# A change to a kernel

A Trainium2 kernel in raw Bass. Each change is traced through the code before it is run; then its result is given, and at the end why.

## The inputs

From the reference program:

~~~python
kernel_name = 'mk_decoder_postln_d1_seqx_r8_08af9e'
~~~

The reference program's inputs, by name, type and shape:

~~~text
x: float32 [2, 256, 512]
ctx_4096: float32 [2, 512, 512]
L0_attn_A_log: float32 [512, 16]
L0_attn_D: float32 [512]
L0_attn_x_proj_w: float32 [48, 512]
L0_attn_dt_proj_w: float32 [512, 16]
L0_attn_dt_proj_b: float32 [512]
L0_xattn_Wq: float32 [512, 4096]
L0_xattn_Wk: float32 [512, 1024]
L0_xattn_Wv: float32 [512, 1024]
L0_xattn_Wo: float32 [4096, 512]
L0_xattn_q_norm_w: float32 [128]
L0_xattn_k_norm_w: float32 [128]
L0_ffn_W_gate: float32 [512, 8]
L0_ffn_b_gate: float32 [8]
L0_ffn_W_e: float32 [8, 512, 512]
L0_ffn_b_e: float32 [8, 512]
~~~

## The kernel

This version passes the check below. Parts that the changes do not touch are left out, as marked.

~~~python
import concourse.bass as bass
from concourse import mybir
from contextlib import ExitStack
fp32 = mybir.dt.float32
fp16 = mybir.dt.float16
u32 = mybir.dt.uint32
ALU = mybir.AluOpType
ACT = mybir.ActivationFunctionType
AX = mybir.AxisListType
P = 128
NB, SX, SC, DM = 2, 256, 512, 512
NT = NB * SX
TT = NT // P
CT = NB * SC // P
HC = DM // P
NS, DTR = 16, 16
NCH = 4
NPC = NS // NCH
KVH, HD, GRP = 8, 128, 4
KX = SX
KL = SC + SX
KT = KL // P
SLOTS = GRP * TT
# ... lines 24 to 30 stand in the diff
    ctx = ExitStack()
    with ctx:
        def sb(name, shape, dt=fp32):
            return ctx.enter_context(nc.sbuf_tensor(name, shape, dt))
        def sem(name):
            return ctx.enter_context(nc.semaphore(name))
        class Arena:
            def __init__(self, name, kbytes):
                self.t, self.at, self.size = sb(name, [P, kbytes * 256]), 0, kbytes * 256
            def view(self, words, dt=fp32):
                v = self.t[:, self.at:self.at + words]
                self.at += words
                assert self.at <= self.size, (self.at, self.size)
                return v if dt == fp32 else v.bitcast(dt)
            def again(self):
                self.at = 0
        kTc = [sb(f"kTc_{s}", [P, KVH, NB * SC], fp16) for s in ("hi", "lo")]
        Vc = [sb(f"Vc_{s}", [P, CT, KVH * HD], fp16) for s in ("hi", "lo")]
        x1 = sb("x1", [P, TT, DM])
        ident = sb("ident", [P, P])
        ones = sb("ones", [P, 1])
        half = sb("half", [P, 8])
        dtb_s = sb("dtb_s", [P, HC])
        dsk_s = sb("dsk_s", [P, HC])
# ... lines 55 to 62 stand in the diff
        mx = sb("mx", [P, SLOTS])
        negb = sb("negb", [P, SLOTS])
        lsum = sb("lsum", [P, SLOTS])
# ... lines 66 to 68 left out
        wg_s = sb("wg_s", [P, HC, NE])
        bg_s = sb("bg_s", [P, NE])
        iot = sb("iot", [P, NE])
        RA = Arena("RA", 48)
        pc = [RA.view(PIECES * 256, fp16).rearrange("p (k n) -> p k n", k=PIECES) for _ in range(2)]
        RA.again()
        q = [RA.view(GRP * NT // 2, fp16).rearrange("p (h n) -> p h n", h=GRP) for _ in range(2)]
        sqq = RA.view(NT)
        pt = [[RA.view(KL // 2, fp16).rearrange("p (k n) -> p k n", k=KT) for _ in range(2)] for _ in range(2)]
        oT = [RA.view(GRP * NT // 2, fp16).rearrange("p (h n) -> p h n", h=GRP) for _ in range(2)]
# ... lines 79 to 102 stand in the diff
        xh = [RB.view(HC * NT // 2, fp16).rearrange("p (c t) -> p c t", c=HC) for _ in range(2)]
        wA = [RB.view(HC * DM // 2, fp16).rearrange("p (c n) -> p c n", c=HC) for _ in range(2)]
        wA_f = RB.view(HC * DM).rearrange("p (c n) -> p c n", c=HC)
        wB = [RB.view(HC * DM // 2, fp16).rearrange("p (c n) -> p c n", c=HC) for _ in range(2)]
# ... lines 107 to 130 stand in the diff
            "o_hi", "o_lo", "wo_mm", "wo_add", "q_mm", "q_hi", "q_sq", "q_lo", "ss_mm", "ss_read", "cq_done",
            "lg_mm", "lg_b", "lg_top", "lg_ix", "lg_f", "lg_eq", "lg_w", "f_mm", "z_done", "relu_done", "acc_done",
# ... lines 133 to 171 stand in the diff
            sp.dma_start(be_s, be.partition_broadcast(P)).then_inc(S["ld_be"], 16)
            with sp.Fori(1, KVH + NE // 2) as i:
                sp.wait_ge(S["a_split"], i)
                sp.dma_start(wA_f, wa[i]).then_inc(S["a_ld"], 16)
                sp.wait_ge(S["b_split"], i)
                sp.dma_start(wB_f, wb[i]).then_inc(S["b_ld"], 16)
            for t in range(TT):
                sp.wait_ge(S["ln_x"], 2 * TT + t + 1)
                sp.dma_start(out[t], x1[:, t, :]).then_inc(S["o_dma"], 16)
            sp.wait_ge(S["o_dma"], 16 * TT)
        @block.gpsimd
        def _(pool):
            pool.memset(ident[:, :], 0.0).then_inc(S["const_ready"], 1)
# ... lines 185 to 188 left out
            pool.memset(half[:, :], -0.5).then_inc(S["const_ready"], 1)
            for e in range(NE):
                pool.memset(iot[:, e:e + 1], float(e)).then_inc(S["const_ready"], 1)
            def waited():
                pool.sem_inc(S["pool_waited"], 1)
            def hi_lo(src, hi, lo, s_hi, n, s_lo):
# ... lines 195 to 225 stand in the diff
                f, w, ld, h, sp_ = ((wA_f, wA, "a_ld", "a_hi", "a_split"), (wB_f, wB, "b_ld", "b_hi", "b_split"))[s]
                if c == 0:
                    pool.wait_ge(S[ld], 16 * i + 16)
                    waited()
                pool.tensor_scalar(w[0][:, c, :], f[:, c, :], 1.0, 1.0, ALU.mult, ALU.mult).then_inc(S[h], 1)
                pool.wait_ge(S[h], 4 * i + c + 1)
                last = pool.tensor_tensor(w[1][:, c, :], f[:, c, :], w[0][:, c, :], ALU.subtract)
                if c == HC - 1:
                    last.then_inc(S[sp_], 1)
            def ln_rstd(k):
                pool.wait_ge(S["ln_mv"], TT * (k + 1))
                pool.tensor_scalar(rstd[:, :], mv[:, :, 1], LN_EPS, 1.0, ALU.add, ALU.mult).then_inc(S["ln_eps"], 1)
# ... lines 238 to 250 stand in the diff
                pool.tensor_tensor(cq[:, h, :], ssq[:, h, :], half[:, 0:TT], ALU.pow).then_inc(S["cq_done"], 1)
            for h in range(GRP - 1):
# ... lines 253 to 282 left out
            pool.wait_ge(S["wo_mm"], 4 * KVH)
            for c in range(HC):
                w_piece(1, KVH, c)
            with pool.Fori(1, NE // 2) as k:
                for c in range(HC):
                    w_piece(0, KVH + k, c, (S["f_mm"], 8 * k - 4) if c == 0 else None)
                for c in range(HC):
                    w_piece(1, KVH + k, c, (S["f_mm"], 8 * k) if c == 0 else None)
# ... lines 291 to 356 stand in the diff
                for blk in range(2):
                    k_square(j, blk)
# ... lines 359 to 361 left out
            def q_evac(g, h, first=False):
                n = 4 * g + h
                act.wait_ge(S["q_mm"], n + 1)
                act.activation(q[0][:, h, :], PG[:, :], ACT.Copy).then_inc(S["q_hi"], 1)
                if not (first and h == 0):
                    act.wait_ge(S["ss_mm"], n)
                act.activation(sqq, PG[:, :], ACT.Square).then_inc(S["q_sq"], 1)
            def slot(g, s, first=False, final=False):
# ... lines 370 to 380 left out
                act.activation(Pb[s % 4], PS[s % 2][:, 0:KL], ACT.Exp, scale=cq[:, h, t:t + 1],
                               bias=negb[:, s:s + 1], accum_out=lsum[:, s:s + 1]).then_inc(S["exp_done"], 1)
# ... lines 383 to 400 left out
            for s in range(3):
# ... lines 402 to 407 left out
                else:
                    act.wait_ge(S["pv_done"], n - 2)
                    act.activation(oT[0][:, 3, :], PO[:, :], ACT.Copy).then_inc(S["o_hi"], 1)
# ... lines 411 to 422 left out
            with act.Fori(1, NE // 2) as ep:
                for u in range(2):
                    for t in range(TT):
# ... lines 426 to 433 stand in the diff
            def step(ins):
# ... lines 435 to 514 stand in the diff
                for t in range(TT):
                    dve.wait_ge(S["ln_st"], TT * k + t + 1)
# ... lines 517 to 519 left out
                for t in range(TT):
                    dve.tensor_scalar(x1[:, t, :], x1[:, t, :], mv[:, t, 0:1], rstd[:, t:t + 1],
                                      ALU.subtract, ALU.mult).then_inc(S["ln_x"], 1)
            def xT_low(k):
# ... lines 524 to 538 stand in the diff
                    v_low(j, blk, *[Vx[w][:, t, 512 * blk:512 * blk + 512] for w in range(2)])
                    k_low(j, blk, *kd[blk])
            def q_low(g, h):
                dve.wait_ge(S["q_hi"], 4 * g + h + 1)
                dve.wait_ge(S["q_sq"], 4 * g + h + 1)
                dve.tensor_tensor(q[1][:, h, :], PG[:, :], q[0][:, h, :], ALU.subtract).then_inc(S["q_lo"], 1)
            def ss_evac(g, h):
                dve.wait_ge(S["ss_mm"], 4 * g + h + 1)
                dve.tensor_scalar(ssq[:, h, :], PG[:, 0:TT], HD * RMS_EPS, None, ALU.add).then_inc(S["ss_read"], 1)
            def pt_low(n, s):
                dve.wait_ge(S["pt_hi"], n - 1)
                dve.tensor_tensor(pt[s % 2][1], PTT[:, 0:KL].rearrange("p (k n) -> p k n", k=KT), pt[s % 2][0],
                                  ALU.subtract).then_inc(S["pt_lo"], 1)
            def o_low(n, h):
                dve.wait_ge(S["o_hi"], n)
                dve.tensor_tensor(oT[1][:, h, :], PO[:, :], oT[0][:, h, :], ALU.subtract).then_inc(S["o_lo"], 1)
# ... lines 555 to 601 left out
            for t in range(TT):
                wo_add(KVH - 1, t)
            dve.wait_ge(S["wo_add"], 4 * KVH)
# ... lines 605 to 611 stand in the diff
                    .then_inc(S["lg_b"], 1)
            for t in range(TT):
# ... lines 614 to 629 left out
            def bias(ep, u, t, first=False):
# ... lines 631 to 654 left out
            norm(2)
# ... lines 656 to 720 stand in the diff
                        if c == 0:
# ... lines 722 to 728 stand in the diff
                j = t + CT
                def srcx(a, c):
                    return xh[a][:, c, bass.ts(t, P)]
# ... lines 732 to 737 left out
            def q_job(g, h):
# ... lines 739 to 741 left out
                for w, a in PASS:
                    for c in range(HC):
                        last = pe.matmul(PG[:, :], wA[w][:, c, h * HD:(h + 1) * HD], xh[a][:, c, :],
# ... lines 745 to 747 left out
            def ss_job(g, h):
                pe.wait_ge(S["q_sq"], 4 * g + h + 1)
                pe.wait_ge(S["q_lo"], 4 * g + h + 1)
                for t in range(TT):
                    last = pe.matmul(PG[:, t:t + 1], sqq[:, t * P:(t + 1) * P], ones[:, :], start=True, stop=True)
                last.then_inc(S["ss_mm"], 1)
            def wo_job(g, t):
# ... lines 755 to 758 left out
                for a, w in PASS:
                    for h in range(GRP):
                        last = pe.matmul(PG[:, :], oT[a][:, h, t * P:(t + 1) * P], wB[w][:, h, :],
# ... lines 762 to 785 left out
            def values(g, s, n, first):
# ... lines 787 to 793 left out
                for w, a in PASS:
                    for k in range(KT):
                        v = Vc[w][:, b * 4 + k, bass.ts(g, HD)] if k < 4 else Vx[w][:, b * 2 + k - 4, bass.ts(g, HD)]
                        last = pe.matmul(PO[:, t * P:(t + 1) * P], v, pt[(s - 3) % 2][a][:, k, :],
# ... lines 798 to 800 left out
            def slot(g, s, first=False, final=False):
# ... lines 802 to 815 left out
                if not final:
                    if s in (9, 11, 13, 15):
# ... lines 818 to 824 left out
                            pe.wait_ge(S["ss_read"], 4 * g + 4 + h)
# ... lines 826 to 832 stand in the diff
                    pe.wait_ge(S["ss_read"], h)
# ... lines 834 to 848 left out
            for t in range(TT):
                pe.wait_ge(S["wo_add"], 4 * (KVH - 1) + t)
# ... lines 851 to 857 stand in the diff
                                     start=(c == 0), stop=(c == HC - 1))
                last.then_inc(S["lg_mm"], 1)
            pe.wait_ge(S["lg_b"], TT)
            pe.wait_ge(S["xT_lo"], 2 * HC)
            def expert(ep, u, first=False):
                pe.wait_ge(S[("a_split", "b_split")[u]], KVH + 1 + ep)
                w = (wA, wB)[u]
                for t in range(TT):
# ... lines 866 to 868 left out
                    for a, l in PASS:
                        for c in range(HC):
                            last = pe.matmul(fbank[t], xh[a][:, c, t * P:(t + 1) * P], w[l][:, c, :],
# ... lines 872 to 879 left out
def flat(a):
    return a.rearrange("p c t -> p (c t)")
def kernel(x, ctx_4096, L0_attn_A_log, L0_attn_D, L0_attn_x_proj_w, L0_attn_dt_proj_w, L0_attn_dt_proj_b,
# ... lines 883 to 889 left out
    def chunked(w, cols):
        w = a(w)
        return w.reshape(HC, P, -1, cols).transpose(2, 1, 0, 3)
    wk, wv = chunked(L0_xattn_Wk, DM), chunked(L0_xattn_Wv, DM)
    ctx_t = a(ctx_4096).reshape(CT, P, HC, P).transpose(0, 3, 2, 1)
    pieces = np.concatenate([wk.transpose(0, 2, 1, 3).reshape(8, P, DM), ctx_t.reshape(CT, P, DM),
                             wv.transpose(0, 2, 1, 3).reshape(8, P, DM)])
    wq = chunked(L0_xattn_Wq, GRP * HD)
    wo = a(L0_xattn_Wo).reshape(KVH, GRP, HD, DM).transpose(0, 2, 1, 3)
    we = a(L0_ffn_W_e).reshape(NE, HC, P, DM).transpose(0, 2, 1, 3)
    arrays = {
        "xT": a(x).reshape(NT, DM).T,
# ... lines 902 to 917 left out
    args = {k: nc.dram_tensor(k, v.shape, mybir.dt.from_np(v.dtype), kind="ExternalInput").ap() for k, v in arrays.items()}
    args["scratch"] = nc.dram_tensor("scratch", (2 * NS, NT), fp32).ap()
    args["out"] = nc.dram_tensor("out", (TT, P, DM), fp32, kind="ExternalOutput").ap()
# ... lines 921 to 923 left out
~~~

## The check

Each version is built for the chip and then run in the instruction-level simulator with its race detector on. The run must end, and the outputs must be finite and agree with the reference within bounds. A version can fail by a data race, a semaphore race, a deadlock, NaN or inf, wrong values, a read of memory that it has not written, or a refusal by the build. The simulator fills memory that was never written with NaN and refuses most reads of bytes that still belong to an earlier tile.

## Change 1, to the kernel above

~~~diff
--- before.py
+++ after.py
@@ -24,7 +24,8 @@
 NE = 8
 RMS_EPS, LN_EPS = 1e-6, 1e-5
 PIECES = 8 + CT + 8
-PC_K, PC_C, PC_V = 0, 8, 16
+PC_K, PC_V = 0, 12
+PC_C = (8, 16)
 SLOT_LD = 4
 def decoder_layer(nc, xT, pieces, wx, wdt, dtb, alog, dskip, qnw, knw, wa, wb,
                   wg, bg, be, scratch, out):
@@ -55,8 +56,9 @@
         A_s = sb("A_s", [P, HC * NS])
         qkw = sb("qkw", [P, 1])
         knw_s = sb("knw_s", [P, 1])
-        ssk = sb("ssk", [P, 2, 4])
-        rk = sb("rk", [P, 2, 4])
+        xd = sb("xd", [P, SX])
+        ssk = sb("ssk", [P, KVH])
+        rk = sb("rk", [P, KVH])
         lnst = sb("lnst", [P, TT, 6])
         mv = sb("mv", [P, TT, 2])
         rstd = sb("rstd", [P, TT])
@@ -79,24 +81,23 @@
         be_s = RA.view(NE * DM).rearrange("p (e n) -> p e n", e=NE)
         zb = [RA.view(DM) for _ in range(2)]
         rb = [RA.view(DM) for _ in range(2)]
-        RB = Arena("RB", 86)
+        RB = Arena("RB", 84)
         Bb = RB.view(NS * SX).rearrange("p (n t) -> p n t", n=NS)
         Cb = RB.view(NS * SX).rearrange("p (n t) -> p n t", n=NS)
         xT_s = RB.view(HC * NT).rearrange("p (c t) -> p c t", c=HC)
         dA = [RB.view(NPC * SX) for _ in range(2)]
         W = [RB.view(NPC * SX) for _ in range(NCH)]
         stg = [RB.view(DM) for _ in range(SLOT_LD)]
-        dt_s = RB.view(HC * NT).rearrange("p (c t) -> p c t", c=HC)
-        kn = RB.view(DM)
-        ksq = RB.view(DM)
-        u_s = RB.view(SX)
-        yt = RB.view(SX)
-        wdt_s, xp_s, wx_s = kn, ksq, yt[:, 0:HC * 48].rearrange("p (c r) -> p c r", c=HC)
+        dt_s = RB.view(NB * HC * SX).rearrange("p (j t) -> p j t", j=NB * HC)
+        kn = [RB.view(DM) for _ in range(2)]
+        u_s = Vc[1][:, CT - 1, 0:512].bitcast(fp32)
+        wdt_s, xp_s, wx_s = kn[0], kn[1], u_s[:, 0:HC * 48].rearrange("p (c r) -> p c r", c=HC)
         dA_all = RB.t[:, 2 * NS * SX + HC * NT:2 * NS * SX + HC * NT + 2 * NPC * SX]
-        W_all = RB.t[:, 2 * NS * SX + HC * NT + 2 * NPC * SX:2 * NS * SX + HC * NT + 2 * NPC * SX + NCH * NPC * SX]
-        sp_e = dA_all[:, 0:HC * NT].rearrange("p (c t) -> p c t", c=HC)
-        sp_l = W_all[:, 0:HC * NT].rearrange("p (c t) -> p c t", c=HC)
-        sp_u = W_all[:, HC * NT:2 * HC * NT].rearrange("p (c t) -> p c t", c=HC)
+        x1_all = x1[:, :, :].rearrange("p t n -> p (t n)")
+        HW = HC * SX
+        sp_e = [dA_all[:, 0:HW], x1_all[:, 0:HW]]
+        sp_l = [dA_all[:, HW:2 * HW], x1_all[:, HW:2 * HW]]
+        sp_u = [Vc[0][:, 4 + 2 * b:6 + 2 * b, :].rearrange("p k n -> p (k n)").bitcast(fp32) for b in range(NB)]
         RB.again()
         kTx = [RB.view(KVH * NT // 2, fp16).rearrange("p (h n) -> p h n", h=KVH) for _ in range(2)]
         Vx = [RB.view(TT * 512, fp16).rearrange("p (k n) -> p k n", k=TT) for _ in range(2)]
@@ -107,24 +108,28 @@
         wB_f = RB.view(HC * DM).rearrange("p (c n) -> p c n", c=HC)
         Pb_at = RB.at
         Pb = [RB.view(KL) for _ in range(4)]
+        RB.at = Pb_at
+        x2T = RB.view(HC * NT).rearrange("p (c t) -> p c t", c=HC)
         lgt, top, wsel, wtmp = (RB.view(TT * NE).rearrange("p (t e) -> p t e", t=TT) for _ in range(4))
         tix = RB.view(TT * NE, u32).rearrange("p (t e) -> p t e", t=TT)
         tixf = RB.view(TT * 2).rearrange("p (t e) -> p t e", t=TT)
-        x2T = RB.t[:, Pb_at:Pb_at + HC * NT].rearrange("p (c t) -> p c t", c=HC)
         def pb(name, banks):
             return ctx.enter_context(nc.psum_tensor(name, [P, banks * 512], fp32))
         PS = [pb("PS0", 2), pb("PS1", 2)]
         PTT, PO, PG = pb("PTT", 2), pb("PO", 1), pb("PG", 1)
-        kvp = [PS[0][:, 0:512], PS[0][:, 512:1024]]
-        ktp, yp, rp = PS[1][:, 0:512], PS[1][:, 512:768], PTT[:, 0:256]
+        kvp = [PS[0][:, 0:512], PS[0][:, 512:1024], PO[:, :], PG[:, :]]
+        ktp = [PS[1][:, 0:512], PS[1][:, 512:1024]]
+        yp = PTT[:, :].rearrange("p (t n) -> p t n", t=2)[:, :, 0:P]
+        dtp = [[PTT[:, c * SX:(c + 1) * SX] for c in range(HC)],
+               [PS[1][:, 512:768], PS[1][:, 768:1024], PG[:, 0:SX], PG[:, SX:2 * SX]]]
         four = [PO[:, :], PG[:, :], PTT[:, 0:512], PTT[:, 512:1024]]
         fbank = [PS[0][:, 0:512], PS[0][:, 512:1024], PS[1][:, 0:512], PS[1][:, 512:1024]]
         S = {n: sem(n) for n in (
             "ld_x", "ld_small", "ld_be", "const_ready", "xp_mm", "xp_sb", "bc_out", "dtl_mm", "sp_abs",
             "sp_exp", "sp_ln", "sp_v", "A_exp", "A_ready", "qkw_ready", "split_v", "split_p", "dt_ready",
             "split_hi_v", "split_hi_p",
-            "zero_ready", "u_ready", "dA_ready", "dBx_ready", "h_ready", "g_ready", "y_mm", "y_add", "y_ready",
-            "r_tr", "r_ev", "kv_mm", "k_sq", "k_ss", "rk_tmp", "k_r", "k_n", "k_tr", "k_hi", "k_lo", "v_hi", "v_lo",
+            "zero_ready", "xd_ready", "u_ready", "dA_ready", "dBx_ready", "h_ready", "g_ready", "pair_added", "y_mm",
+            "r_ev", "kv_mm", "k_sq", "rk_tmp", "k_r", "k_n", "k_tr", "k_hi", "k_lo", "v_hi", "v_lo",
             "ln_st", "ln_mv", "ln_eps", "ln_rstd", "ln_x", "xT_tr", "xT_hi", "xT_lo", "xT_f",
             "a_ld", "a_hi", "a_split", "b_ld", "b_hi", "b_split",
             "s_mm", "mx_done", "negb_done", "exp_done", "rl_done", "norm_done", "t_done", "pt_hi", "pt_lo", "pv_done",
@@ -133,39 +138,27 @@
             "o_dma", "pool_waited")}
         pc_ld = [sem(f"pc_ld{k}") for k in range(SLOT_LD)]
         bc_ld = [sem(f"bc_ld{c}") for c in range(NCH)]
-        N_SMALL = 10
+        N_SMALL = 9
         block = ctx.enter_context(nc.Block())
+        def bc_chunk(eng, b, c):
+            for dst, row in ((Bb, 0), (Cb, NS)):
+                src = scratch[row + c * NPC:row + (c + 1) * NPC, b * SX:(b + 1) * SX]
+                eng.dma_start(dst[:, c * NPC:(c + 1) * NPC, :], src.partition_broadcast(P)).then_inc(bc_ld[c], 16)
         @block.sync
         def _(sp):
             sp.dma_start(xT_s, xT.rearrange("(c p) t -> p c t", p=P)).then_inc(S["ld_x"], 16)
-            small = [(wx_s, wx.rearrange("(c p) r -> p c r", p=P)), (wdt_s[0:DTR, :], wdt), (dtb_s[:, :], dtb),
-                     (A_s[:, :], alog), (dsk_s[:, :], dskip), (qkw[:, :], qnw), (knw_s[:, :], knw)]
-            for dst, src in small:
-                sp.dma_start(dst, src).then_inc(S["ld_small"], 16)
             def piece(i, k):
                 sp.dma_start(stg[k], pieces[i * SLOT_LD + k, :, :]).then_inc(pc_ld[k], 16)
-            def bc(b):
-                for c in range(NCH):
-                    if b:
-                        sp.wait_ge(S["g_ready"], HC * NCH * b - NCH + c + 1)
-                    for dst, row in ((Bb, 0), (Cb, NS)):
-                        src = scratch[row + c * NPC:row + (c + 1) * NPC, b * SX:(b + 1) * SX]
-                        sp.dma_start(dst[:, c * NPC:(c + 1) * NPC, :], src.partition_broadcast(P)).then_inc(bc_ld[c], 16)
             for k in range(SLOT_LD):
                 piece(0, k)
-            sp.wait_ge(S["xp_sb"], 1)
-            sp.dma_start(scratch, xp_s[DTR:DTR + 2 * NS, :]).then_inc(S["bc_out"], 16)
-            sp.wait_ge(S["bc_out"], 16)
-            bc(0)
             with sp.Fori(1, PIECES // SLOT_LD) as i:
                 for k in range(SLOT_LD):
                     sp.wait_ge(S["split_v"] if k < 2 else S["split_p"], 2 * i - 1 + k % 2)
                     piece(i, k)
-            sp.dma_start(wg_s[:, :, :], wg.rearrange("(c p) e -> p c e", p=P)).then_inc(S["ld_small"], 16)
-            sp.dma_start(bg_s[:, :], bg.partition_broadcast(P)).then_inc(S["ld_small"], 16)
-            bc(1)
-            sp.wait_ge(S["r_ev"], NB * HC)
-            sp.wait_ge(S["y_ready"], NB * HC)
+            for c in range(NCH):
+                sp.wait_ge(S["g_ready"], HC * NCH - NCH + c + 1)
+                bc_chunk(sp, 1, c)
+            sp.wait_ge(S["r_ev"], NB * HC + 1)
             sp.dma_start(wA_f, wa[0]).then_inc(S["a_ld"], 16)
             sp.dma_start(wB_f, wb[0]).then_inc(S["b_ld"], 16)
             sp.wait_ge(S["kv_mm"], 4 * (CT + TT))
@@ -195,31 +188,49 @@
                 pool.tensor_scalar(hi, src, 1.0, 1.0, ALU.mult, ALU.mult).then_inc(s_hi, 1)
                 pool.wait_ge(s_hi, n + 1)
                 pool.tensor_tensor(lo, src, hi, ALU.subtract).then_inc(s_lo, 1)
-            for i in range(PIECES // SLOT_LD):
+            def split(i):
                 for k in (2, 3):
                     pool.wait_ge(pc_ld[k], 16 * i + 16)
                     hi_lo(stg[k], pc[0][:, i * SLOT_LD + k, :], pc[1][:, i * SLOT_LD + k, :],
                           S["split_hi_p"], 2 * i + k - 2, S["split_p"])
-            def rk_of(j, blk):
-                pool.wait_ge(S["k_ss"], 2 * j + blk + 2)
+            def rk_of(j):
+                pool.wait_ge(S["k_sq"], 2 * j + 2)
                 waited()
-                pool.tensor_scalar(rk[:, blk, :], ssk[:, blk, :], 1.0 / HD, RMS_EPS, ALU.mult, ALU.add)\
-                    .then_inc(S["rk_tmp"], 1)
-                pool.wait_ge(S["rk_tmp"], 2 * j + blk + 1)
-                pool.tensor_tensor(rk[:, blk, :], rk[:, blk, :], half[:, 0:4], ALU.pow).then_inc(S["k_r"], 1)
-            for b in range(NB):
-                with pool.Fori(0, HC) as i:
-                    j = i + HC * b
-                    for c in range(NCH):
-                        pool.wait_ge(bc_ld[c], 32 * (b + 1))
-                        if c == 0:
-                            pool.wait_ge(S["u_ready"], j + 1)
-                        pool.wait_ge(S["y_mm"], NCH * j + c + 1)
-                        ub = u_s.unsqueeze(1).broadcast_to([P, NPC, SX])
-                        pool.tensor_tensor(W[c].rearrange("p (n t) -> p n t", n=NPC), Bb[:, c * NPC:(c + 1) * NPC, :],
-                                           ub, ALU.mult).then_inc(S["dBx_ready"], 1)
-                        if c >= 1 and c < 3:
-                            rk_of(j, c - 1)
+                pool.tensor_scalar(rk[:, :], ssk[:, :], 1.0 / HD, RMS_EPS, ALU.mult, ALU.add).then_inc(S["rk_tmp"], 1)
+                pool.wait_ge(S["rk_tmp"], j + 1)
+                pool.tensor_tensor(rk[:, :], rk[:, :], half[:, :], ALU.pow).then_inc(S["k_r"], 1)
+            def scan_step(b, i, first=False):
+                j = i + HC * b
+                pool.tensor_tensor(u_s, dt_s[:, j, :], xT_s[:, i, b * SX:(b + 1) * SX], ALU.mult)\
+                    .then_inc(S["u_ready"], 1)
+                for c in range(NCH):
+                    pool.wait_ge(bc_ld[c], 32 * (b + 1))
+                    if c == 0:
+                        pool.wait_ge(S["u_ready"], j + 1)
+                    pool.wait_ge(S["pair_added"] if c % 2 == 0 else S["y_mm"], 2 * j + c // 2 + 1)
+                    ub = u_s.unsqueeze(1).broadcast_to([P, NPC, SX])
+                    pool.tensor_tensor(W[c].rearrange("p (n t) -> p n t", n=NPC), Bb[:, c * NPC:(c + 1) * NPC, :],
+                                       ub, ALU.mult).then_inc(S["dBx_ready"], 1)
+                    if c == 2:
+                        rk_of(j)
+                if first:
+                    split(3)
+                    split(4)
+                for c in (0, 2):
+                    pool.wait_ge(S["g_ready"], NCH * j + c + 2)
+                    pool.tensor_tensor(W[c + 1], W[c + 1], W[c], ALU.add).then_inc(S["pair_added"], 1)
+                    if first and c == 0:
+                        split(5)
+            for i in range(3):
+                split(i)
+            pool.sem_inc(S["pair_added"], 2)
+            pool.wait_ge(S["dt_ready"], 1)
+            scan_step(0, 0, first=True)
+            with pool.Fori(1, HC) as i:
+                scan_step(0, i)
+            pool.wait_ge(S["dt_ready"], 2)
+            with pool.Fori(0, HC) as i:
+                scan_step(1, i)
             def w_piece(s, i, c, free=None):
                 if free:
                     pool.wait_ge(*free)
@@ -238,13 +249,11 @@
                 pool.wait_ge(S["ln_eps"], k + 1)
                 pool.tensor_tensor(rstd[:, :], rstd[:, :], half[:, 0:TT], ALU.pow).then_inc(S["ln_rstd"], 1)
             ln_rstd(0)
-            pool.wait_ge(S["y_ready"], NB * HC)
-            pool.wait_ge(S["r_tr"], NB * HC)
+            pool.wait_ge(S["y_mm"], 2 * NB * HC + 2)
             for c in range(HC):
                 w_piece(0, 0, c)
             with pool.Fori(CT, CT + TT) as j:
-                for blk in range(2):
-                    rk_of(j, blk)
+                rk_of(j)
             def cq_of(n):
                 h = n[1]
                 pool.wait_ge(S["ss_read"], 4 * n[0] + h + 1)
@@ -291,66 +300,86 @@
             ln_rstd(2)
         @block.scalar
         def _(act):
+            small = [(wx_s, wx.rearrange("(c p) r -> p c r", p=P)), (wdt_s[0:DTR, :], wdt), (dtb_s[:, :], dtb),
+                     (A_s[:, :], alog), (dsk_s[:, :], dskip), (qkw[:, :], qnw), (knw_s[:, :], knw),
+                     (wg_s[:, :, :], wg.rearrange("(c p) e -> p c e", p=P)), (bg_s[:, :], bg.partition_broadcast(P))]
+            assert len(small) == N_SMALL
+            for dst, src in small:
+                act.dma_start(dst, src).then_inc(S["ld_small"], 16)
             act.wait_ge(S["xp_mm"], 1)
             act.activation(xp_s[0:48, :], PS[1][0:48, 512:1024], ACT.Copy).then_inc(S["xp_sb"], 1)
-            act.wait_ge(S["ld_small"], 16 * 7)
+            act.wait_ge(S["xp_sb"], 1)
+            act.dma_start(scratch, xp_s[DTR:DTR + 2 * NS, :]).then_inc(S["bc_out"], 16)
+            act.wait_ge(S["ld_small"], 16 * N_SMALL)
             act.activation(A_s[:, :], A_s[:, :], ACT.Exp).then_inc(S["A_exp"], 1)
-            for c in range(HC):
-                act.wait_ge(S["dtl_mm"], c + 1)
-                act.activation(dt_s[:, c, :], four[c], ACT.Abs, bias=dtb_s[:, c:c + 1]).then_inc(S["sp_abs"], 1)
-            act.wait_ge(S["sp_abs"], HC)
-            act.activation(sp_e, dt_s, ACT.Exp, scale=-1.0).then_inc(S["sp_exp"], 1)
-            act.wait_ge(S["sp_exp"], 1)
-            act.activation(sp_l, sp_e, ACT.Ln, bias=1.0).then_inc(S["sp_ln"], 1)
-            act.wait_ge(S["dt_ready"], 1)
+            for b in range(NB):
+                for c in range(HC):
+                    act.wait_ge(S["dtl_mm"], HC * b + c + 1)
+                    act.activation(dt_s[:, HC * b + c, :], dtp[b][c], ACT.Abs, bias=dtb_s[:, c:c + 1])\
+                        .then_inc(S["sp_abs"], 1)
+                if b == 0:
+                    act.wait_ge(S["bc_out"], 16)
+                    for c in range(NCH):
+                        bc_chunk(act, 0, c)
+                act.wait_ge(S["sp_abs"], HC * (b + 1))
+                act.activation(sp_e[b], flat(dt_s[:, HC * b:HC * b + HC, :]), ACT.Exp, scale=-1.0)\
+                    .then_inc(S["sp_exp"], 1)
+            for b in range(NB):
+                act.wait_ge(S["sp_exp"], b + 1)
+                act.activation(sp_l[b], sp_e[b], ACT.Ln, bias=1.0).then_inc(S["sp_ln"], 1)
             act.wait_ge(S["A_ready"], 1)
             act.wait_ge(S["zero_ready"], 2)
-            def exps(i, b, c):
-                j = i + HC * b
+            def exps(j, c):
+                i = j[1]
+                j = j[0]
                 act.wait_ge(S["h_ready"], NCH * j + c + 1)
                 for n in range(NPC):
-                    last = act.activation(dA[c % 2][:, n * SX + 1:(n + 1) * SX], dt_s[:, i, b * SX + 1:(b + 1) * SX],
+                    last = act.activation(dA[c % 2][:, n * SX + 1:(n + 1) * SX], dt_s[:, j, 1:SX],
                                           ACT.Exp, scale=A_s[:, bass.ds(i * NS + c * NPC + n, 1)])
                 last.then_inc(S["dA_ready"], 1)
             def k_square(j, blk):
                 act.wait_ge(S["kv_mm"], 4 * j + blk + 1)
-                act.wait_ge(S["k_ss"], 2 * j + blk + 1)
-                act.activation(ksq, kvp[blk], ACT.Square).then_inc(S["k_sq"], 1)
+                act.wait_ge(S["k_tr"], 2 * j + blk + 1)
+                for h in range(4):
+                    last = act.activation(kn[blk][:, h * HD:(h + 1) * HD], kvp[blk][:, h * HD:(h + 1) * HD], ACT.Square,
+                                          accum_out=ssk[:, 4 * blk + h:4 * blk + h + 1])
+                last.then_inc(S["k_sq"], 1)
             def k_high(j, blk, dst):
-                act.wait_ge(S["k_tr"], 2 * j + blk + 2)
-                act.activation(dst, ktp.rearrange("p (h t) -> p h t", h=4), ACT.Copy, scale=qkw[:, 0:1])\
+                act.wait_ge(S["k_tr"], 2 * j + blk + 3)
+                act.activation(dst, ktp[blk].rearrange("p (h t) -> p h t", h=4), ACT.Copy, scale=qkw[:, 0:1])\
                     .then_inc(S["k_hi"], 1)
             def v_high(j, blk, dst):
                 act.wait_ge(S["kv_mm"], 4 * j + 2 + blk + 1)
-                act.activation(dst, kvp[blk], ACT.Copy).then_inc(S["v_hi"], 1)
-            act.wait_ge(S["bc_out"], 16)
-            act.wait_ge(S["qkw_ready"], 1)
+                act.activation(dst, kvp[2 + blk], ACT.Copy).then_inc(S["v_hi"], 1)
+            act.wait_ge(S["qkw_ready"], 2)
+            act.wait_ge(S["dt_ready"], 1)
             for b in range(NB):
+                if b:
+                    act.wait_ge(S["dt_ready"], 2)
                 with act.Fori(0, HC) as i:
                     j = i + HC * b
                     kd = [kTc[0][:, 4 * k:4 * k + 4, bass.ts(j, P)] for k in range(2)]
                     vd = [Vc[0][:, j, 512 * k:512 * k + 512] for k in range(2)]
-                    exps(i, b, 0)
-                    exps(i, b, 1)
+                    act.activation(xd[:, :], xT_s[:, i, b * SX:(b + 1) * SX], ACT.Copy, scale=dsk_s[:, bass.ds(i, 1)])\
+                        .then_inc(S["xd_ready"], 1)
+                    exps((j, i), 0)
+                    exps((j, i), 1)
                     k_square(j, 0)
-                    exps(i, b, 2)
+                    exps((j, i), 2)
                     k_square(j, 1)
-                    exps(i, b, 3)
+                    exps((j, i), 3)
                     v_high(j, 0, vd[0])
+                    v_high(j, 1, vd[1])
                     k_high(j, 0, kd[0])
                     k_high(j, 1, kd[1])
-                    v_high(j, 1, vd[1])
-                    act.wait_ge(S["r_tr"], j + 1)
-                    act.activation(x1[:, 2 * b:2 * b + 2, bass.ts(i, P)], rp.rearrange("p (t c) -> p t c", t=2),
-                                   ACT.Copy).then_inc(S["r_ev"], 1)
+                    act.wait_ge(S["y_mm"], 2 * j + 4)
+                    act.activation(x1[:, 2 * b:2 * b + 2, bass.ts(i, P)], yp, ACT.Copy).then_inc(S["r_ev"], 1)
             def xT_high(k, wide):
                 for c in range(HC):
                     act.wait_ge(S["xT_tr"], HC * k + c + 1)
                     if wide:
                         act.activation(x2T[:, c, :], four[c], ACT.Copy).then_inc(S["xT_f"], 1)
                     act.activation(xh[0][:, c, :], four[c], ACT.Copy).then_inc(S["xT_hi"], 1)
-            act.wait_ge(S["y_ready"], NB * HC)
-            act.wait_ge(S["dBx_ready"], NB * HC * NCH)
             xT_high(0, False)
             with act.Fori(0, TT) as t:
                 j = t + CT
@@ -426,8 +455,18 @@
                         relu(ep, u, t)
         @block.vector
         def _(dve):
-            dve.wait_ge(S["ld_small"], 16 * 7)
+            def split(i, k):
+                dve.wait_ge(pc_ld[k], 16 * i + 16)
+                dve.tensor_copy(pc[0][:, i * SLOT_LD + k, :], stg[k]).then_inc(S["split_hi_v"], 1)
+                dve.wait_ge(S["split_hi_v"], 2 * i + k + 1)
+                dve.tensor_tensor(pc[1][:, i * SLOT_LD + k, :], stg[k], pc[0][:, i * SLOT_LD + k, :], ALU.subtract)\
+                    .then_inc(S["split_v"], 1)
+            dve.wait_ge(S["ld_small"], 16 * N_SMALL)
             dve.tensor_tensor(qkw[:, :], qkw[:, :], knw_s[:, :], ALU.mult).then_inc(S["qkw_ready"], 1)
+            dve.tensor_scalar(dsk_s[:, :], dsk_s[:, :], 1.0, None, ALU.add).then_inc(S["qkw_ready"], 1)
+            for i in range(2):
+                split(i, 0)
+                split(i, 1)
             dve.wait_ge(S["A_exp"], 1)
             dve.tensor_scalar(A_s[:, :], A_s[:, :], -1.0, None, ALU.mult).then_inc(S["A_ready"], 1)
             v = [0]
@@ -435,80 +474,73 @@
                 v[0] += 1
                 ins.then_inc(S["sp_v"], 1)
                 dve.wait_ge(S["sp_v"], v[0])
-            dve.wait_ge(S["sp_exp"], 1)
-            step(dve.tensor_scalar(sp_u, sp_e, 1.0, None, ALU.add))
-            step(dve.scalar_tensor_tensor(flat(dt_s), flat(sp_u), -1.0, flat(sp_e), ALU.add, ALU.subtract))
-            step(dve.reciprocal(sp_u, sp_u))
-            step(dve.tensor_tensor(dt_s, dt_s, sp_u, ALU.mult))
-            dve.wait_ge(S["sp_ln"], 1)
-            step(dve.tensor_tensor(sp_l, sp_l, dt_s, ALU.subtract))
-            for c in range(HC):
-                last = dve.tensor_scalar(dt_s[:, c, :], four[c], dtb_s[:, c:c + 1], 0.0, ALU.add, ALU.max)
-            step(last)
-            dve.tensor_tensor(dt_s, dt_s, sp_l, ALU.add).then_inc(S["dt_ready"], 1)
-            dve.wait_ge(S["sp_ln"], 1)
-            dve.wait_ge(S["dt_ready"], 1)
-            for k in range(2):
-                z = dA[k].rearrange("p (n t) -> p n t", n=NPC)[:, :, 0:1]
-                dve.memset(z, 0.0).then_inc(S["zero_ready"], 1)
-            dve.sem_inc(S["y_mm"], NCH)
-            dve.sem_inc(S["h_ready"], 2)
-            def split(i, k):
-                dve.wait_ge(pc_ld[k], 16 * i + 16)
-                dve.tensor_copy(pc[0][:, i * SLOT_LD + k, :], stg[k]).then_inc(S["split_hi_v"], 1)
-                dve.wait_ge(S["split_hi_v"], 2 * i + k + 1)
-                dve.tensor_tensor(pc[1][:, i * SLOT_LD + k, :], stg[k], pc[0][:, i * SLOT_LD + k, :], ALU.subtract)\
-                    .then_inc(S["split_v"], 1)
-            with dve.Fori(0, PIECES // SLOT_LD) as i:
-                split(i, 0)
-                split(i, 1)
-            def k_sums(j, blk):
-                dve.wait_ge(S["k_sq"], 2 * j + blk + 1)
-                dve.tensor_reduce(ssk[:, blk, :], ksq.rearrange("p (h d) -> p h d", h=4), AX.X, ALU.add)\
-                    .then_inc(S["k_ss"], 1)
-            def k_norm(j, blk, first=False):
-                dve.wait_ge(S["k_r"], 2 * j + blk + 1)
-                dve.wait_ge(S["k_tr"], 2 * j + blk + 1)
-                dve.tensor_tensor(kn.rearrange("p (h d) -> p h d", h=4), kvp[blk].rearrange("p (h d) -> p h d", h=4),
-                                  rk[:, blk, :].unsqueeze(2).broadcast_to([P, 4, HD]), ALU.mult).then_inc(S["k_n"], 1)
+            for b in range(NB):
+                e, l, u = sp_e[b], sp_l[b], sp_u[b]
+                d = flat(dt_s[:, HC * b:HC * b + HC, :])
+                dve.wait_ge(S["sp_exp"], b + 1)
+                step(dve.tensor_scalar(u, e, 1.0, None, ALU.add))
+                step(dve.scalar_tensor_tensor(d, u, -1.0, e, ALU.add, ALU.subtract))
+                step(dve.reciprocal(u, u))
+                step(dve.tensor_tensor(d, d, u, ALU.mult))
+                if b == 0:
+                    split(2, 0)
+                    split(2, 1)
+                dve.wait_ge(S["sp_ln"], b + 1)
+                step(dve.tensor_tensor(l, l, d, ALU.subtract))
+                for c in range(HC):
+                    last = dve.tensor_scalar(dt_s[:, HC * b + c, :], dtp[b][c], dtb_s[:, c:c + 1], 0.0, ALU.add, ALU.max)
+                step(last)
+                dve.tensor_tensor(d, d, l, ALU.add).then_inc(S["dt_ready"], 1)
+                if b == 0:
+                    dve.wait_ge(S["dt_ready"], 1)
+                    for k in range(2):
+                        z = dA[k].rearrange("p (n t) -> p n t", n=NPC)[:, :, 0:1]
+                        dve.memset(z, 0.0).then_inc(S["zero_ready"], 1)
+                    dve.sem_inc(S["h_ready"], 2)
+            def k_norm(j, blk):
+                dve.wait_ge(S["k_r"], j + 1)
+                dve.tensor_tensor(kn[blk].rearrange("p (h d) -> p h d", h=4), kvp[blk].rearrange("p (h d) -> p h d", h=4),
+                                  rk[:, 4 * blk:4 * blk + 4].unsqueeze(2).broadcast_to([P, 4, HD]), ALU.mult).then_inc(S["k_n"], 1)
             def k_low(j, blk, hi, lo):
                 dve.wait_ge(S["k_hi"], 2 * j + blk + 1)
-                dve.scalar_tensor_tensor(lo, ktp.rearrange("p (h t) -> p h t", h=4), qkw[:, 0:1], hi,
+                dve.scalar_tensor_tensor(lo, ktp[blk].rearrange("p (h t) -> p h t", h=4), qkw[:, 0:1], hi,
                                          ALU.mult, ALU.subtract).then_inc(S["k_lo"], 1)
             def v_low(j, blk, hi, lo):
                 dve.wait_ge(S["v_hi"], 2 * j + blk + 1)
-                dve.tensor_tensor(lo, kvp[blk], hi, ALU.subtract).then_inc(S["v_lo"], 1)
-            for b in range(NB):
-                with dve.Fori(0, HC) as i:
-                    j = i + HC * b
-                    kd = [[kTc[w][:, 4 * k:4 * k + 4, bass.ts(j, P)] for w in range(2)] for k in range(2)]
-                    vd = [[Vc[w][:, j, 512 * k:512 * k + 512] for w in range(2)] for k in range(2)]
-                    def scan(c):
-                        dve.wait_ge(S["dA_ready"], NCH * j + c + 1)
-                        dve.wait_ge(S["dBx_ready"], NCH * j + c + 1)
-                        dve.tensor_tensor_scan(W[c], dA[c % 2], W[c], 0.0, ALU.mult, ALU.add).then_inc(S["h_ready"], 1)
-                        dve.wait_ge(S["h_ready"], NCH * j + c + 3)
-                        dve.tensor_tensor(W[c], W[c], Cb[:, c * NPC:(c + 1) * NPC, :].rearrange("p n t -> p (n t)"),
-                                          ALU.mult).then_inc(S["g_ready"], 1)
-                    xs = xT_s[:, i, b * SX:(b + 1) * SX]
-                    dve.tensor_tensor(u_s, dt_s[:, i, b * SX:(b + 1) * SX], xs, ALU.mult).then_inc(S["u_ready"], 1)
-                    scan(0)
-                    scan(1)
-                    k_sums(j, 0)
-                    scan(2)
-                    k_sums(j, 1)
-                    k_norm(j, 0)
-                    scan(3)
-                    v_low(j, 0, *vd[0])
-                    k_low(j, 0, *kd[0])
-                    k_norm(j, 1)
-                    dve.wait_ge(S["y_mm"], NCH * j + 2 * NCH)
-                    dve.scalar_tensor_tensor(yt, xs, dsk_s[:, bass.ds(i, 1)], yp, ALU.mult, ALU.add)\
-                        .then_inc(S["y_add"], 1)
-                    dve.wait_ge(S["y_add"], j + 1)
-                    dve.tensor_tensor(yt, yt, xs, ALU.add).then_inc(S["y_ready"], 1)
-                    k_low(j, 1, *kd[1])
-                    v_low(j, 1, *vd[1])
+                dve.tensor_tensor(lo, kvp[2 + blk], hi, ALU.subtract).then_inc(S["v_lo"], 1)
+            def scan_step(b, i, first=False):
+                j = i + HC * b
+                kd = [[kTc[w][:, 4 * k:4 * k + 4, bass.ts(j, P)] for w in range(2)] for k in range(2)]
+                vd = [[Vc[w][:, j, 512 * k:512 * k + 512] for w in range(2)] for k in range(2)]
+                def scan(c):
+                    dve.wait_ge(S["dA_ready"], NCH * j + c + 1)
+                    dve.wait_ge(S["dBx_ready"], NCH * j + c + 1)
+                    dve.tensor_tensor_scan(W[c], dA[c % 2], W[c], 0.0, ALU.mult, ALU.add).then_inc(S["h_ready"], 1)
+                    dve.wait_ge(S["h_ready"], NCH * j + c + 3)
+                    dve.tensor_tensor(W[c], W[c], Cb[:, c * NPC:(c + 1) * NPC, :].rearrange("p n t -> p (n t)"),
+                                      ALU.mult).then_inc(S["g_ready"], 1)
+                def splits(g):
+                    if first:
+                        split(g, 0)
+                        split(g, 1)
+                scan(0)
+                scan(1)
+                splits(3)
+                scan(2)
+                splits(4)
+                k_norm(j, 0)
+                k_norm(j, 1)
+                scan(3)
+                splits(5)
+                v_low(j, 0, *vd[0])
+                v_low(j, 1, *vd[1])
+                k_low(j, 0, *kd[0])
+                k_low(j, 1, *kd[1])
+            scan_step(0, 0, first=True)
+            with dve.Fori(1, HC) as i:
+                scan_step(0, i)
+            with dve.Fori(0, HC) as i:
+                scan_step(1, i)
             def norm(k):
                 for t in range(TT):
                     dve.bn_stats(lnst[:, t, :], x1[:, t, :]).then_inc(S["ln_st"], 1)
@@ -524,15 +556,12 @@
                 for c in range(HC):
                     dve.wait_ge(S["xT_hi"], HC * k + c + 1)
                     dve.tensor_tensor(xh[1][:, c, :], four[c], xh[0][:, c, :], ALU.subtract).then_inc(S["xT_lo"], 1)
-            dve.wait_ge(S["r_ev"], NB * HC)
+            dve.wait_ge(S["r_ev"], NB * HC + 1)
             norm(0)
-            dve.wait_ge(S["dBx_ready"], NB * HC * NCH)
             xT_low(0)
             with dve.Fori(0, TT) as t:
                 j = t + CT
                 kd = [[kTx[w][:, 4 * k:4 * k + 4, bass.ts(t, P)] for w in range(2)] for k in range(2)]
-                k_sums(j, 0)
-                k_sums(j, 1)
                 k_norm(j, 0)
                 k_norm(j, 1)
                 for blk in range(2):
@@ -605,7 +634,6 @@
             norm(1)
             xT_low(1)
             dve.wait_ge(S["const_ready"], 4 + NE)
-            dve.wait_ge(S["ld_small"], 16 * 9)
             for t in range(TT):
                 dve.wait_ge(S["lg_mm"], TT)
                 dve.tensor_tensor(lgt[:, t, :], fbank[0][:, t * NE:(t + 1) * NE], bg_s[:, :], ALU.add)\
@@ -656,65 +684,72 @@
         @block.tensor
         def _(pe):
             pe.wait_ge(S["ld_x"], 16)
-            pe.wait_ge(S["ld_small"], 16 * 7)
+            pe.wait_ge(S["ld_small"], 16 * N_SMALL)
             for c in range(HC):
                 last = pe.matmul(PS[1][0:48, 512:1024], wx_s[:, c, :], xT_s[:, c, :], start=(c == 0), stop=(c == HC - 1))
             last.then_inc(S["xp_mm"], 1)
             pe.wait_ge(S["xp_sb"], 1)
-            for c in range(HC):
-                pe.matmul(four[c], wdt_s[0:DTR, c * P:(c + 1) * P], xp_s[0:DTR, :], start=True, stop=True)\
-                    .then_inc(S["dtl_mm"], 1)
+            for b in range(NB):
+                for c in range(HC):
+                    pe.matmul(dtp[b][c], wdt_s[0:DTR, c * P:(c + 1) * P], xp_s[0:DTR, b * SX:(b + 1) * SX],
+                              start=True, stop=True).then_inc(S["dtl_mm"], 1)
             pe.wait_ge(S["const_ready"], 2)
-            pe.wait_ge(S["dt_ready"], 1)
             PASS = ((0, 0), (0, 1), (1, 0))
             def kv_block(j, blk, src, w0):
                 if blk < 2:
-                    pe.wait_ge(S["v_lo"], 2 * j + blk + 1)
+                    pe.wait_ge(S["k_n"], 2 * j + blk + 1)
                 else:
-                    pe.wait_ge(S["k_n"], 2 * j + blk - 1)
+                    pe.wait_ge(S["v_lo"], 2 * j + blk - 1)
                 m = 0
                 for a, w in PASS:
                     for c in range(HC):
-                        last = pe.matmul(kvp[blk % 2], src(a, c), pc[w][:, w0 + c, :], start=(m == 0), stop=(m == 11))
+                        last = pe.matmul(kvp[blk], src(a, c), pc[w][:, w0 + c, :], start=(m == 0), stop=(m == 11))
                         m += 1
                 last.then_inc(S["kv_mm"], 1)
             def k_transpose(j, blk):
-                pe.wait_ge(S["k_n"], 2 * j + blk + 1)
+                pe.wait_ge(S["k_n"], 2 * j + blk + 3)
                 pe.wait_ge(S["k_lo"], 2 * j + blk + 1)
                 for h in range(4):
-                    last = pe.transpose(ktp[:, h * P:(h + 1) * P], kn[:, h * P:(h + 1) * P], ident[:, :])
+                    last = pe.transpose(ktp[blk][:, h * P:(h + 1) * P], kn[blk][:, h * P:(h + 1) * P], ident[:, :])
                 last.then_inc(S["k_tr"], 1)
-            def y_sum(j, c):
-                pe.wait_ge(S["g_ready"], NCH * j + c + 1)
-                for n in range(NPC):
-                    last = pe.matmul(yp, ident[:, :], W[c][:, n * SX:(n + 1) * SX], start=(c == 0 and n == 0),
-                                     stop=(c == NCH - 1 and n == NPC - 1))
+            def y_sum(b, i, pair):
+                j = i + HC * b
+                if pair == 0:
+                    pe.wait_ge(S["xd_ready"], j + 1)
+                    pe.wait_ge(S["r_ev"], j + 1)
+                    for t in range(2):
+                        pe.matmul(yp[:, t, :], xd[:, t * P:(t + 1) * P], ident[:, :], start=True, stop=False)
+                pe.wait_ge(S["pair_added"], 2 * j + pair + 3)
+                for t in range(2):
+                    for n in range(NPC):
+                        at = n * SX + t * P
+                        last = pe.matmul(yp[:, t, :], W[2 * pair + 1][:, at:at + P], ident[:, :], start=False,
+                                         stop=(pair == 1 and n == NPC - 1))
                 last.then_inc(S["y_mm"], 1)
             pe.sem_inc(S["v_lo"], 2)
-            pe.sem_inc(S["k_lo"], 1)
-            pe.sem_inc(S["k_tr"], 1)
-            pe.sem_inc(S["k_ss"], 1)
-            pe.wait_ge(S["split_v"], PIECES // 2)
-            pe.wait_ge(S["split_p"], PIECES // 2)
+            pe.sem_inc(S["k_lo"], 2)
+            pe.sem_inc(S["k_tr"], 2)
+            pe.sem_inc(S["k_n"], 2)
+            pe.sem_inc(S["y_mm"], 2)
+            pe.sem_inc(S["r_ev"], 1)
             for b in range(NB):
                 with pe.Fori(0, HC) as i:
                     j = i + HC * b
                     def src(a, c):
-                        return pc[a][:, PC_C + j, c * P:(c + 1) * P]
+                        return pc[a][:, PC_C[b] + j, c * P:(c + 1) * P]
+                    def splits(groups):
+                        pe.wait_ge(S["split_v"], 2 * groups)
+                        pe.wait_ge(S["split_p"], 2 * groups)
+                    splits((3, 6)[b])
                     kv_block(j, 0, src, PC_K)
                     kv_block(j, 1, src, PC_K + 4)
-                    y_sum(j, 0)
-                    y_sum(j, 1)
+                    splits((5, 6)[b])
                     kv_block(j, 2, src, PC_V)
                     k_transpose(j, 0)
-                    y_sum(j, 2)
+                    kv_block(j, 3, src, PC_V + 4)
                     k_transpose(j, 1)
-                    y_sum(j, 3)
-                    kv_block(j, 3, src, PC_V + 4)
-                    pe.wait_ge(S["y_ready"], j + 1)
-                    for t in range(2):
-                        last = pe.transpose(rp[:, t * P:(t + 1) * P], yt[:, t * P:(t + 1) * P], ident[:, :])
-                    last.then_inc(S["r_tr"], 1)
+                    y_sum(b, i, 0)
+                    y_sum(b, i, 1)
             def xT_transpose(k):
                 for c in range(HC):
                     for t in range(TT):
@@ -722,7 +757,7 @@
                             pe.wait_ge(S["ln_x"], TT * k + t + 1)
                         last = pe.transpose(four[c][:, t * P:(t + 1) * P], x1[:, t, c * P:(c + 1) * P], ident[:, :])
                     last.then_inc(S["xT_tr"], 1)
-            pe.wait_ge(S["r_ev"], NB * HC)
+            pe.wait_ge(S["r_ev"], NB * HC + 1)
             xT_transpose(0)
             pe.wait_ge(S["xT_lo"], HC)
             with pe.Fori(0, TT) as t:
@@ -826,7 +861,7 @@
                         q_job(g + 1, h)
                     if s in (10, 12, 14):
                         ss_job(g + 1, (s - 10) // 2)
-            pe.wait_ge(S["k_lo"], 2 * (CT + TT) + 1)
+            pe.wait_ge(S["k_lo"], 2 * (CT + TT) + 2)
             pe.wait_ge(S["v_lo"], 2 * (CT + TT) + 2)
             for h in range(GRP):
                 if h:
@@ -851,7 +886,6 @@
                 wo_job(KVH - 1, t)
             xT_transpose(1)
             pe.wait_ge(S["xT_f"], HC)
-            pe.wait_ge(S["ld_small"], 16 * 9)
             for t in range(TT):
                 for c in range(HC):
                     last = pe.matmul(fbank[0][:, t * NE:(t + 1) * NE], x2T[:, c, t * P:(t + 1) * P], wg_s[:, c, :],
~~~

### Trace

1. Hunks in diff order.
 - Constants: `PC_K, PC_V = 0, 12`, `PC_C = (8, 16)`.
 - Buffers: new `xd`; `ssk` and `rk` flattened to 8 columns.
 - RB arena: 84 KB; `dt_s` is batch-major; two `kn`; `u_s` inside `Vc[1]`; `sp_*` inside dA, `x1` and `Vc[0]`.
 - PSUM: `kvp` on 4 banks, `ktp` on 2, `yp` over both PTT banks, `dtp` at 256 columns per chunk.
 - Semaphores: `xd_ready` and `pair_added` added; `y_ready`, `r_tr`, `k_ss`, `y_add` removed.
 - SP: small loads and the batch-0 B/C loads move to ACT.
 - Pool: splits interleaved with scan steps, pair adds, one `rk_of` per j.
 - ACT: softplus per batch, `k_square` with accumulators, `xd`.
 - DVE: softplus per batch, splits, scan, no `k_sums`.
 - PE: `dtp` matmuls, `kv_block` on four banks, `y_sum` fed with W as the stationary operand.
 - Tail: thresholds for `k_lo` and `ld_small`.

2. Space in RB. First layout: 4096 + 4096 + 2048 + 2048 + 4096 + 2048 + 2048 + 1024 = 21504 words, and 84 * 256 = 21504. Second layout: kTx 4096, Vx 4096, xh 2048, wA 2048, wA_f 2048, wB 2048, wB_f 2048 make 18432; Pb adds 3072, giving 21504. The rewound tail needs 2048 + 128 + 32 + 8, less than 3072. Against the old 86 KB, the arena gives back 2 KB and `xd` takes 1 KB. Both asserts hold.

3. Does `u_s` collide with V data? It is 256 words at row 7 of `Vc[1]`. `v_low(7, 0)` writes there after `scan(3)` of j=7, whose `dBx_ready` wait of 32 covers Pool's last read of `u_s`. `wx_s` in the same bytes is read by the xp matmuls before `xp_sb`, and Pool writes only after `dt_ready`. The overlap is ordered.

4. Do the softplus scratches collide? `sp_u[0]` is rows 4,5 and `sp_u[1]` rows 6,7 of `Vc[0]`. ACT writes row 4 at j=4, behind `dt_ready` 2. `sp_e[1]` and `sp_l[1]` lie in `x1`; the first `r_ev` write needs `y_mm` 4, hence pair adds, hence `g_ready`, which DVE raises after its batch-1 softplus on its FIFO queue. Closed.

5. `kn[0]` and `kn[1]` hold `wdt_s` and `xp_s`. Both batches of dt matmuls precede the first `kv_mm` on PE, which `k_square` awaits. The scratch DMA has `bc_out` 16, awaited by ACT before its loop. Closed.

6. W reuse, with `pair_added` preset to 2 and `y_mm` to 2. At j=0, Pool waits `pair_added` 1, `y_mm` 1, `pair_added` 2, `y_mm` 2: all met. At j=1, W[0] needs 3, which the first add of j=0 gives; W[1] needs `y_mm` 3, the first sum of j=0. At j=7, W[3] needs 16 = 2 + 14. `y_sum` pair 0 of j=0 needs `pair_added` 3, so the first add is done. `r_ev` waits j+1 with one preset, so `yp` is evacuated before its next start. The drain wait is 2*8+2 = 18.

7. K pipeline. `k_square(0, 0)` needs `k_tr` 1 of preset 2. `rk_of(0)` needs `k_sq` 2; `k_norm` needs `k_r` 1; `k_transpose(0, 0)` needs `k_n` 3, preset 2 plus one. `kv_block(1, 0)` needs `k_n` 3, so its bank has been read. Closing `k_lo` is 2*12 + 2. Does ACT's `k_square(0, 1)` before `exps(3)` cycle with DVE? DVE's `k_norm` needs the two squares and scans 0 to 2, which precede. No cycle appears.

8. Is PE blocked by splits? Batch 0 needs groups 0 to 2 for K, then groups 3 and 4 for V; `splits(5)` waits 10. DVE does `splits(3)` and `splits(4)` before `k_norm`, and Pool does 3 and 4 before its adds. SP feeds group i after group i-1 is split. Progress is possible, and PE reads only split pieces by count.

9. PSUM in softplus. `dtp[0][0]` and `dtp[0][1]` share PTT bank 0. ACT waits `dtl_mm` c+1 and reads columns 0:256 while PE may write 256:512. The Trainium skill (PSUM page) calls an engine read beside a TensorE write in one bank and quadrant a collision even at different columns. No wait separates chunk 0's read from chunk 1's write. The bytes are disjoint, so whether the check reports it depends on its treatment of banks. This stays open as a possible fault.

10. Which data do the pieces hold? The host builds `np.concatenate([wk..., ctx_t..., wv...])`: wk in 0..7, ctx in 8..15, wv in 16..23. No hunk touches it. SP loads `pieces[i * SLOT_LD + k]`, and the splits store it at `pc[..][:, i * SLOT_LD + k]`, so the order is preserved.

11. The readers now use `PC_V = 12`. `kv_block(j, 2, src, PC_V)` reads `w0 + c` = 12..15, which are ctx tiles 4..7; block 3 reads 16..19, wv's first four pieces. For batch 1, `PC_C[1] + j` with j=4..7 gives 20..23, which are wv's last four pieces, taken as context. Batch 0 context, 8..11, is still right. The split schedule assumes groups 3,4 to be wv and group 5 the second context; the array does not match.

12. Effect: context V of batch 0 is ctx times ctx for one half, and K of batch 1 is made from weights. All of these are finite numbers of matching shape; K is normalised with epsilon, so no NaN follows. Attention reads `Vc` and `kTc` in every head, so outputs of both batches change.

13. Weighing. Spaces and counters close, and the step 9 bank sharing is only a possible report. The host layout mismatch of steps 10 and 11 is certain on every schedule, and would show as finite outputs beyond the bounds. The forecast is wrong values, with a bank conflict report as the alternative.

Verdict before the run: it gives wrong values (chance of passing: 3 in 100).

### Result

The version failed with a data race.

~~~text
PsumBankConflict: PSUM bank conflict (core 0): Activation READ(PTT) and the earlier PE WRITE(PTT) both use PSUM bank 4, partitions 0-31, and nothing orders them: the earlier instruction is PE instruction #6 and engine Activation is only synchronized with PE instructions through #5.
Prior Instruction I-3164 :  PE Matmult out=[dt.float32@PTT_set+256:[[1024, 128], [1, 256]]] in=[dt.float32@RB_set+20992:[[21504, 16], [1, 256]], dt.float32@RB_set+20608:[[21504, 16], [1, 128]]] start_tensor_calc=True stop_tensor_calc=True tile_size=(32, 128) tile_position=(0, 0)  update:S[dtl_mm]++1
Current Instruction I-815 : ACT Activation wait:S[dtl_mm]>=1 out=[dt.float32@RB_set+18432:[[21504, 128], [1, 256]]] in=[dt.float32@PTT_set:[[1024, 128], [1, 256]], dt.float32@dtb_s_set:[[4, 128], [1, 1]], 1, 0] func=ActivationFunctionType.Abs  update:S[sp_abs]++1
~~~

## Trying a fix

Step 9 found it: ACT's Abs `I-815` reads `PTT` after `S[dtl_mm]>=1`, PE #5, while PE #6, `I-3164`, writes `PTT_set+256` in bank 4. ACT must await the bank's second matmul, in both batches. Steps 10 and 11 name the host's piece order, mended too.

~~~diff
--- before.py
+++ after.py
@@ -315,5 +315,5 @@
             for b in range(NB):
                 for c in range(HC):
-                    act.wait_ge(S["dtl_mm"], HC * b + c + 1)
+                    act.wait_ge(S["dtl_mm"], HC * b + 2 * (c // 2) + 2)
                     act.activation(dt_s[:, HC * b + c, :], dtp[b][c], ACT.Abs, bias=dtb_s[:, c:c + 1])\
                         .then_inc(S["sp_abs"], 1)
@@ -927,6 +927,7 @@
     wk, wv = chunked(L0_xattn_Wk, DM), chunked(L0_xattn_Wv, DM)
     ctx_t = a(ctx_4096).reshape(CT, P, HC, P).transpose(0, 3, 2, 1)
-    pieces = np.concatenate([wk.transpose(0, 2, 1, 3).reshape(8, P, DM), ctx_t.reshape(CT, P, DM),
-                             wv.transpose(0, 2, 1, 3).reshape(8, P, DM)])
+    ctx_p = ctx_t.reshape(CT, P, DM)
+    pieces = np.concatenate([wk.transpose(0, 2, 1, 3).reshape(8, P, DM), ctx_p[:CT // NB],
+                             wv.transpose(0, 2, 1, 3).reshape(8, P, DM), ctx_p[CT // NB:]])
     wq = chunked(L0_xattn_Wq, GRP * HD)
     wo = a(L0_xattn_Wo).reshape(KVH, GRP, HD, DM).transpose(0, 2, 1, 3)
~~~

The waits become 2, 2, 4, 4 and 6, 6, 8, 8, so each bank of `dtp` has both its matmuls before ACT reads it. PE raises all eight counts without waiting on ACT's Abs, so no cycle arises. The host now gives 8 + 4 + 8 + 4 = 24 pieces, with `wv` at 12 and the second context at 20, as `PC_V` and `PC_C` read. A further race in the rebuilt pipeline or the left-out tail lines remains the risk; a pass is more likely. Chance of passing: 77 in 100.

The patched version passed the check.

The run confirms that the two hunks together pass the check; neither was tested alone, and the patched version was not run on a chip. This is a cure: ACT reads a `dtp` bank only after both of its matmuls, and may still read one bank while PE fills another. Only the overlap of one chunk's Abs with the matmul into the same bank is given up. The change's packed `dtp` and its piece order stay.

## Why change 1 failed

What decides is the Trainium skill's rule on its PSUM page: a TensorE write and a ScalarE read on one bank and quadrant at once raise `PSUM_COLLISION`, even on disjoint columns, and colliding reads mostly return wrong data. Before the change, `four[c]` gave each chunk a whole bank, so the per-chunk wait sufficed.

The second fault's rule is that the host's order of `pieces` has to match the ranges that `PC_K`, `PC_C` and `PC_V` name.

A chip is exposed to the bank fault too. Whether the two instructions overlap in a given run depends on timing, and that was not run.

The trace in hindsight. Step 9 went wrong only in its weight. It found the pair and recited the collision rule, then said that "whether the check reports it depends on its treatment of banks". The check runs with a race detector, and the rule that the step cited already makes unordered use of the shared bank a fault. No wait orders the second write and the first read either way, and the pair stands near the start of the program, before any output can be compared.

Step 13 then ranked a later fault above it, calling only that one certain. Steps 10 and 11 are sound in their counts, and the patched version puts the second half of the context after the V weights, as they require. The failing run stopped before any output comparison, and no run had the bank fault mended with the old piece order, so the wrong values that the trace forecast were never observed.

To carry over. When a change packs several matmul outputs into one PSUM bank where each had its own, check that each ACT or DVE read is ordered, before or after, against every PE write to that bank and quadrant. A per-chunk count orders the read only after the writes up to that chunk, and leaves the next write to the bank free to overlap it.
